# A change to a kernel

A Trainium2 kernel in raw Bass. Each change is traced through the code before it is run; then its result is given, and at the end why.

## The inputs

The reference program's inputs, by name, type and shape:

~~~text
x: float32 [32, 128, 128]
ctx_1024: float32 [32, 120, 128]
fside_BxSxS2_0: float32 [32, 128, 120]
mask_1x1xSxS2_bk0: bool [1, 1, 128, 120]
mask_BxS2_bf0: bool [32, 120]
g_xattn: float32 [2]
g_ffn: float32 [2]
L0_xattn_w_q: float32 [128, 128]
L0_xattn_w_k: float32 [128, 128]
L0_xattn_w_v: float32 [128, 128]
L0_xattn_w_o: float32 [128, 128]
L0_ffn_gate_w: float32 [64, 128]
L0_ffn_gate_b: float32 [64]
L0_ffn_w1: float32 [64, 88, 128]
L0_ffn_w2: float32 [64, 128, 88]
L0_ffn_w3: float32 [64, 88, 128]
L0_ffn_ws1: float32 [176, 128]
L0_ffn_ws2: float32 [128, 176]
L0_ffn_ws3: float32 [176, 128]
L1_xattn_in_proj_weight: float32 [384, 128]
L1_xattn_in_proj_bias: float32 [384]
L1_xattn_out_w: float32 [128, 128]
L1_xattn_out_b: float32 [128]
L1_xattn_head_scales: float32 [16]
L1_ffn_Wr: float32 [128, 8]
L1_ffn_W1: float32 [8, 128, 512]
L1_ffn_b1: float32 [8, 512]
L1_ffn_W2: float32 [8, 512, 128]
L1_ffn_b2: float32 [8, 128]
~~~

## The kernel

This version passes the check below. Parts that the changes do not touch are left out, as marked.

~~~python
from contextlib import ExitStack
import concourse.bass as bass
from concourse import mybir
F32 = mybir.dt.float32
BF16 = mybir.dt.bfloat16
U32 = mybir.dt.uint32
I32 = mybir.dt.int32
U8 = mybir.dt.uint8
ALU = mybir.AluOpType
ACT = mybir.ActivationFunctionType
AX = mybir.AxisListType
B, S, D = 32, 128, 128
KV = 120
H, DK = 16, 8
G = 4
N = B * S
E0, K0, CAP, I0 = 64, 6, 64, 88
SI = 2 * I0
E1, I1 = 8, 512
K1 = N * 2 // E1
# ... lines 21 to 25 left out
AHEAD, BEHIND = 4, 4
LOOP_FROM, LOOP_TO = 8, 28
# ... lines 28 to 39 stand in the diff
            self.eng.wait_ge(self.sem, value)
    def note(self, instruction):
# ... lines 42 to 48 stand in the diff
            self.eng.wait_ge(self.sem, value)
    def end(self):
        assert self.k == self.per_batch, (self.k, self.per_batch)
class Chain(Steps):
    steps, made = None, 0
    def __init__(self, eng):
        super().__init__(eng, Chain.steps, 0, 0)
        self.k = Chain.made
# ... lines 57 to 77 left out
def on(i, offset):
    if isinstance(i, int):
        return i + offset if 0 <= i + offset < B else None
    return i + offset
# ... lines 82 to 93 left out
def setup_block(nc, t, d, sem, ps):
# ... lines 95 to 106 left out
    with nc.Block() as block:
# ... lines 108 to 117 left out
        def _(pe):
            pe.wait_ge(perm_made, 1)
            nc.tensor.matmul(ps[0][:, 0:2], t.perm[:], t.qkvb[:, 0:2], start=True, stop=True).then_inc(permuted, 1)
        @block.gpsimd
        def _(pool):
# ... lines 123 to 134 left out
            nc.gpsimd.affine_select(out=t.qmask4[:], in_=t.qmask4[:], compare_op=ALU.is_ge, fill=0.0, base=DK - 1,
                                    pattern=[[DK, G], [32, G]], channel_multiplier=-1).then_inc(consts_made, 1)
# ... lines 137 to 141 left out
            for tile in (t.same, t.earlier):
                c.then(nc.gpsimd.memset(tile[:], 1.0))
# ... lines 144 to 150 stand in the diff
            c.then(nc.gpsimd.iota(t.iota_t[:], pattern=[[0, 1]], base=0, channel_multiplier=128))
# ... lines 152 to 161 left out
        def _(act):
            act.wait_ge(numbered, 1)
            nc.scalar.activation(t.slotno[:], t.iota_s[:], ACT.Copy).then_inc(slots_made, 1)
            act.wait_ge(loaded, 16 * (8 + len(loads)))
            nc.scalar.activation(t.gate[:], t.graw[:], ACT.Tanh).then_inc(gates, 1)
# ... lines 167 to 190 left out
def attention_block(nc, L, t, d, sem_, ps):
    def sem(name):
        return sem_(f"{name}_{L}")
    ev = Named()
    ev.ctx_loaded = sem("ctx_loaded")
    ev.rows_stored = sem("rows_stored")
    ev.stats1 = sem("stats1")
    ev.rstd1 = sem("rstd1")
    ev.xn = sem("xn")
    ev.xT = sem("xT")
    ev.xTc = sem("xTc")
    ev.qkv = sem("qkv")
    ev.q_kept = sem("q_kept")
    ev.q_heads = sem("q_heads")
    ev.k_kept = sem("k_kept")
    ev.v_kept = sem("v_kept")
    ev.scores = sem("scores")
    ev.mins = sem("mins")
    ev.exped = sem("exped")
    ev.turned = sem("turned")
    ev.pt_dve = sem("pt_dve")
    ev.pt_act = sem("pt_act")
    ev.pv = sem("pv")
    ev.out = sem("out")
    ev.proj = sem("proj")
    ev.resid = sem("resid")
    ev.stats2 = sem("stats2")
    ev.rstd2 = sem("rstd2")
    ev.xn2 = sem("xn2")
    ev.xT2 = sem("xT2")
    ev.xT2c = sem("xT2c")
    ev.logits = sem("logits")
# ... lines 223 to 234 stand in the diff
        ev.sel_kept = sem("sel_kept")
        ev.cleared = sem("choices_cleared")
    else:
        ev.bias_loaded = sem("bias_loaded")
        ev.bias_parts = sem("bias_parts")
        ev.p0 = sem("p0")
        ev.p3 = sem("p3")
        ev.y_loaded = sem("expert_rows_loaded")
        ev.ysum = sem("ysum")
        ev.y_used = sem("y_used")
        ev.outb = sem("outb")
        ev.sums_cleared = sem("sums_cleared")
    wq, wk, wv, wo = t.wqT[L], t.wkT[L], t.wvT[L], t.woT[L]
    sc_w = E0 if L == 0 else E1
    M, PV, TB, SC = ps[0], ps[1], ps[2:4], ps[4:8]
    xT_ps, xT2_ps = M[:, 0:S], M[:, S:2 * S]
    q_ps, k_ps, v_ps = M[:, 0:S], M[:, S:S + KV], M[0:KV, S + KV:S + KV + D]
    lg_ps = M[:, S + KV + D:S + KV + D + sc_w]
# ... lines 253 to 259 stand in the diff
    def heads(bank):
        return bank[:, 0:G * KV].rearrange("p (j k) -> p j k", j=G)
    with nc.Block() as block:
        @block.sync
        def _(sp):
# ... lines 265 to 307 left out
        def _(pe):
# ... lines 309 to 314 left out
            def project(b, u):
                pe.wait_ge(ev.xTc, b + 1)
                pe.wait_ge(ev.ctx_loaded, 16 * (b + 1))
                nc.tensor.matmul(q_ps, wq[:], t.xnT[:, u, :], start=True, stop=True)
                nc.tensor.matmul(k_ps, wk[:], t.ctx[:, u, :], start=True, stop=True)
                nc.tensor.matmul(v_ps, t.ctx[:, u, :], wv[:], start=True, stop=True).then_inc(ev.qkv, 1)
            def logits(b, u):
                router = t.gateT if L == 0 else t.wrT
                nc.tensor.matmul(lg_ps, t.xT2[:, u, :], router[:], start=True, stop=True).then_inc(ev.logits, 1)
            def biases(b, u, r):
                if L == 1:
                    pe.wait_ge(ev.bias_parts, b + 1)
                used(pe, ev.exped, G * (b - 1) + r + 1)
                parts = [t.mask0[:]] if L == 0 else [t.bp[:, u, x, :] for x in range(3)]
# ... lines 329 to 339 stand in the diff
                        if j == G - 1:
# ... lines 341 to 358 stand in the diff
                for out, col in ((pv_ps, None), (sum_ps, t.headcols)):
                    for j in range(G):
                        w = t.Vb[0:KV, v, j, 32 * r:32 * r + 32] if col is None else col[0:KV, r, :]
                        mm = nc.tensor.matmul(out[32 * j:32 * j + 32, :], w,
                                              t.PT[0:KV, r, S * j:S * j + S], start=(r == 0 and col is None),
                                              stop=(r == G - 1), skip_group_check=True)
                mm.then_inc(ev.pv, 1)
            def project_out(b, u):
                pe.wait_ge(ev.out, b + 1)
                nc.tensor.matmul(o_ps, t.oT[:, u, :], wo[:], start=True, stop=True).then_inc(ev.proj, 1)
# ... lines 369 to 414 stand in the diff
            def keep_projections(b, u, v):
                act.wait_ge(ev.qkv, b + 1)
                if on_logits(b) is not None:
                    act.wait_ge(ev.negmax, on_logits(b) + 1)
# ... lines 419 to 430 left out
            def exponentials(b, r):
                act.wait_ge(ev.mins, G * b + r + 1)
                used(act, ev.turned, G * (b - 1) + r + 1)
                for j in range(G):
                    e = nc.scalar.activation(t.P[:, r, j, :], heads(SC[r])[:, j, :], ACT.Exp,
                                             bias=t.mx[:, G * r + j:G * r + j + 1], scale=-1.0)
                e.then_inc(ev.exped, 1)
# ... lines 438 to 451 left out
            def copy_x2(b, u):
# ... lines 453 to 455 left out
                nc.scalar.activation(t.xT2[:, u, :], xT2_ps, ACT.Copy).then_inc(ev.xT2c, 1)
            def router_exp(b, u):
                act.wait_ge(ev.negmax, b + 1)
                used(act, ev.payload, b - 1)
                nc.scalar.activation(t.ex[:, u, 0:sc_w], lg_ps, ACT.Exp, bias=t.negmax[:, u, :],
                                     accum_out=t.exsum[:, u, :]).then_inc(ev.rexp, 1)
# ... lines 462 to 493 stand in the diff
                    c.then(power)
                    power = nc.gpsimd.tensor_tensor(t.rstd[:, k, u, :], t.rstd[:, k, u, :], t.rowany[:], ALU.mult)
                power.then_inc(ready, 1)
                c.end()
            def split_bias(m, u):
                Apart.wait(pool, ev.bias_loaded, 16 * (m + 1))
                Apart.wait(pool, ev.scores, G * (m - 1))
# ... lines 501 to 516 left out
            def expert_sum(m, u):
# ... lines 518 to 520 left out
                half, third = t.yrows[:, u, 0:3 * D], t.yrows[:, u, 3 * D:6 * D]
# ... lines 522 to 526 left out
            def add_out_bias(n):
                Apart.wait(pool, ev.xn, n + 1)
                nc.gpsimd.tensor_tensor(at(t.X, n), at(t.X, n), t.outbg[:], ALU.add).then_inc(ev.outb, 1)
# ... lines 530 to 533 left out
            def keep_xT(p, u):
                Apart.wait(pool, ev.xT2c, p + 1)
# ... lines 536 to 552 stand in the diff
                    rstd(on(i, -1), w, 1, ev.stats2, ev.rstd2, ev.p2)
# ... lines 554 to 557 left out
        def _(dve):
# ... lines 559 to 567 left out
            def norm1(n, u, c):
                dve.wait_ge(ev.stats1, n + 1)
                dve.wait_ge(ev.rstd1, n + 1)
                used(dve, ev.xT, n - 1)
                ve.tensor_scalar(t.xn[:, u, :], at(t.X, n), t.mv[:, 0, u, 0:1], t.rstd[:, 0, u, :],
                                 ALU.subtract, ALU.mult).then_inc(ev.xn, 1)
            def head_min(i, r):
                dve.wait_ge(ev.scores, G * i + r + 1)
                ve.tensor_reduce(t.mx[:, G * r:G * r + G], heads(SC[r]), AX.X, ALU.min).then_inc(ev.mins, 1)
# ... lines 577 to 596 left out
            def residual(p, u):
# ... lines 598 to 600 left out
                ve.scalar_tensor_tensor(at(t.X, p), o_ps, attn_gate, at(t.X, p), ALU.mult,
                                        ALU.add).then_inc(ev.resid, 1)
            def stats2(p, u, c):
                Apart.wait(dve, ev.resid, p + 1)
                stats(p, u, 1, ev.stats2, c)
            def norm2(p, u, v):
                dve.wait_ge(ev.stats2, p + 1)
                dve.wait_ge(ev.rstd2, p + 1)
# ... lines 609 to 620 stand in the diff
            def biased0(p, u, v, c):
                c.settle()
                c.note(ve.tensor_scalar(t.payload[:, v, D:D + E0], t.ex[:, u, :], t.exrec[:], None, ALU.mult))
                c.note(ve.scalar_tensor_tensor(t.biased[:], t.ex[:, u, :], t.exrec[:], t.gb[:], ALU.mult, ALU.add))
            def top0(p, c):
                c.settle(apart=True)
                c.then(ve.max(t.top8[:], t.biased[:]))
                c.note(ve.memset(t.top8[:, K0:8], BIG))
            def mark0(p, c):
                c.settle(apart=True)
                c.note(ve.match_replace(t.marked[:], t.top8[:], t.biased[:], BIG))
            def choose0(p, u, c):
                c.settle()
                used(dve, ev.sel_kept, p - 1)
                ve.tensor_tensor(t.sel[:, u, :], t.marked[:], t.biased[:], ALU.not_equal).then_inc(ev.sel, 1)
# ... lines 636 to 639 left out
            def router1(p, u, v, c):
                c.settle()
                c.then(ve.tensor_scalar(t.payload[:, v, D:PAY1], t.ex[:, u, 0:E1], t.exrec[:], None, ALU.mult))
                dst = t.scores1[:, :, p:p + 1] if isinstance(p, int) else t.scores1[:, :, bass.ds(p, 1)]
# ... lines 644 to 698 stand in the diff
def experts0_block(nc, t, d, sem, ps):
    T4 = 4
    NB = B // T4
# ... lines 702 to 720 left out
    CUM = ps[4:8]
    FIRST = ps[3][:, 0:E0 // 4]
    PICK = ps[5:8]
    Z, Y, TP = ps[4], (ps[5], ps[7]), ps[6]
# ... lines 725 to 740 left out
    with nc.Block() as block:
# ... lines 742 to 892 left out
        def _(dve):
# ... lines 894 to 929 left out
            def count(n):
                dve.wait_ge(l_pick, n + 1)
                for h in range(2):
                    bank = PICK[n % 3][:, 129 * h:129 * h + 129]
                    ve.tensor_scalar(t.place_junk[:, 2 * (n % 3) + h, :], bank[:, 0:128], t.place_rank[:], bank[:, 128:129],
                                     ALU.is_le, ALU.add,
                                     accum_out=t.place_tokf[:, 2 * n + h:2 * n + h + 1]).then_inc(l_counted, 1)
# ... lines 937 to 975 left out
            for g in range(NG):
# ... lines 977 to 984 left out
                ve.tensor_tensor(t.gT[:, g % 2, :], pair(n)[1][0:I0, :], t.silu[:, n % 2, :],
                                 ALU.mult).then_inc(r_u, 1)
                if g + 1 < NB:
                    gated(g + 1, 1)
# ... lines 989 to 1012 stand in the diff
            c = Chain(dve)
            c.note(ve.memset(t.firsts[:], float(N)))
            c.note(ve.memset(t.lasts[:], 0.0))
# ... lines 1016 to 1044 stand in the diff
                                        accum_out=t.cnt[:, h:h + 1]))
                c.note(ve.tensor_scalar(t.eq[:, h, :], t.sT[:, h, :], thr, 0.0, ALU.is_equal, ALU.add,
                                        accum_out=t.cnt2[:, h:h + 1]))
            c.settle()
            ve.memset(t.junk[:, 0, 0:1], 0.0).then_inc(copied, 1)
            ve.memset(t.junk[:, 0, 1:2], 0.0).then_inc(copied, 1)
# ... lines 1051 to 1053 left out
            dve.wait_ge(summed, 2)
# ... lines 1055 to 1065 left out
            ve.memset(t.junk[:, 0, 0:1], 0.0).then_inc(copied, 1)
            dve.wait_ge(summed, 3)
            c.note(ve.tensor_copy(t.first[:], ps[4][:, 0:2]))
            c.then(ve.tensor_tensor(t.last[:], ps[4][:, 0:2], t.cnt3[:], ALU.add))
            c.end()
def experts1_block(nc, t, d, sem, ps):
# ... lines 1072 to 1078 stand in the diff
    ev.counted = sem("moe_counted")
    ev.picked = sem("moe_picked")
    ev.listed = sem("moe_listed")
    ev.placing = sem("moe_placing")
    ev.gathered = [sem(f"moe_gathered{u}") for u in range(2)]
    ev.placed = [sem(f"moe_placed{u}") for u in range(2)]
    ev.turned = sem("moe_turned")
    ev.turned_copied = sem("moe_turned_copied")
    ev.hidden = sem("moe_hidden")
    ev.gelu = sem("moe_gelu")
    ev.out = sem("moe_out")
    ev.scaled = sem("moe_scaled")
    ev.weights = sem("moe_weights")
    ev.sums = [sem(f"moe_sums_loaded{q}") for q in range(PARTS)]
    ev.summed = sem("moe_summed")
    ev.stored = sem("moe_stored")
    ev.v_y = sem("moe_v_y")
    ev.gate_ready = sem("moe_gate_ready")
    HB, Y, TB = ps[0:4], ps[4:6], ps[6:8]
# ... lines 1098 to 1103 stand in the diff
        @block.sync
        def _(sp):
# ... lines 1106 to 1112 left out
                sp.dma_start(t.b2x[:, u, :], d.b2x[e:e + 1, :].rearrange("o d -> (o d)").partition_broadcast(128)
                             ).then_inc(ev.weights, 16)
# ... lines 1115 to 1122 stand in the diff
            load(1)
            for e in range(E1):
                if e + 2 < E1:
                    load(e + 2)
                load_sums(e)
            for q in range(PARTS):
                sp.wait_ge(ev.summed, PARTS * (E1 - 1) + q + 1)
                sp.dma_start(d.out[BP * q:BP * q + BP].rearrange("b p d -> p b d"),
                             t.X[:, BP * q:BP * q + BP, :]).then_inc(ev.stored, 16)
            sp.wait_ge(ev.stored, 16 * PARTS)
        @block.tensor
        def _(pe):
            def pick(e, k, copied=0):
                if k % HALF == 0:
                    pe.wait_ge(ev.oh, 2 * e + k // HALF + 1)
# ... lines 1138 to 1140 left out
                                 start=True, stop=False)
                nc.tensor.matmul(TB[k % 2][:, 0:129], t.oh[:, 128 * k:128 * k + 128], t.counts_lo[:, e, :],
# ... lines 1143 to 1149 stand in the diff
                                                 t.ident[:])
                    mm.then_inc(ev.turned, 1)
            def hidden(e, s):
                if s == 0:
                    pe.wait_ge(ev.weights, 64 * (e + 1))
                pe.wait_ge(ev.turned_copied, 2 * e + s + 1)
                for c in range(C1):
# ... lines 1157 to 1164 stand in the diff
                for k in range(4):
                    if s == 0 and e + 3 < E1:
                        pick(e + 3, 2 * k, 2 * (e + 1) if k == 0 else 0)
                        pick(e + 3, 2 * k + 1, 2 * (e + 1) if k == 0 else 0)
                    for c in range(C1):
                        mm = nc.tensor.matmul(Y[s][:, D * k:D * k + D], t.ge[:, s, c, 128 * k:128 * k + 128],
# ... lines 1171 to 1181 stand in the diff
                hidden(e, 1)
# ... lines 1183 to 1187 left out
        def _(act):
# ... lines 1189 to 1233 left out
        def _(dve):
# ... lines 1235 to 1243 left out
            def ranges(e, half):
                part = slice(512 * half, 512 * half + 512)
                later(dve, ev.picked, NT * (e - 1) + HALF * (half + 1))
                c.then(ve.tensor_scalar(t.oh[:, part], t.slotno[:, part], t.firsts[:, e:e + 1], None, ALU.is_ge))
                ve.scalar_tensor_tensor(t.oh[:, part], t.slotno[:, part], t.lasts[:, e:e + 1], t.oh[:, part], ALU.is_lt,
                                        ALU.mult).then_inc(ev.oh, 1)
            def count(e, half):
                for k in range(HALF * half, HALF * half + HALF):
                    dve.wait_ge(ev.picked, NT * e + k + 1)
                    ve.tensor_scalar(t.junk2[:, k % 2, :], TB[k % 2][:, 0:128], t.rank[:, k:k + 1],
                                     TB[k % 2][:, 128:129], ALU.is_le, ALU.add,
                                     accum_out=t.tokf[:, e % 2, k:k + 1]).then_inc(ev.counted, 1)
            def keep_list(e, half):
                part = slice(HALF * half, HALF * half + HALF)
                dve.wait_ge(ev.counted, NT * e + HALF * (half + 1))
                ve.tensor_copy(t.tokens[:, e, part], t.tokf[:, e % 2, part]).then_inc(ev.listed, 1)
                ve.tensor_scalar(t.sum_rows[:, e, part], t.tokf[:, e % 2, part], float(E1), float(e), ALU.mult,
                                 ALU.add).then_inc(ev.placing, 1)
# ... lines 1262 to 1266 left out
            def scale(e, s):
# ... lines 1268 to 1275 left out
                ve.tensor_tensor(y, y, t.gs[:, e % 2, 4 * s:4 * s + 4].unsqueeze(2).broadcast_to([128, 4, D]),
                                 ALU.mult).then_inc(ev.scaled, 1)
            def add_sums(e):
                for q in range(PARTS):
# ... lines 1280 to 1314 stand in the diff
    d.x = dram["x"]
# ... lines 1316 to 1348 left out
    d.sums = nc.dram_tensor("expert_sums", [B, S, E1 * D], F32, kind="Internal").ap()
# ... lines 1350 to 1352 left out
    with ExitStack() as ctx:
        def sem(name):
            return ctx.enter_context(nc.semaphore(name))
# ... lines 1356 to 1361 stand in the diff
        t.gate = tile(ctx, "gate", [4], F32)
        t.graw = tile(ctx, "graw", [4], F32)
        t.ident = tile(ctx, "ident", [128], F32)
        t.identb = tile(ctx, "identb", [128], BF16)
        t.scores1 = tile(ctx, "scores1", [E1, B], F32)
        t.minus_half = tile(ctx, "minus_half", [1], F32)
        t.XT = tile(ctx, "XT", [B, D], F32)
# ... lines 1369 to 1371 left out
        t.same = tile(ctx, "same", [128], F32)
        t.same_b = tile(ctx, "same_b", [128], BF16)
        t.earlier = tile(ctx, "earlier", [128], F32)
        ps = [ctx.enter_context(nc.psum_tensor(f"bank{k}", [128, 512], F32)) for k in range(8)]
        with ExitStack() as ex0:
# ... lines 1377 to 1418 left out
            t.kept = tile(ex0, "kept", [B], F32, KV)
# ... lines 1420 to 1428 left out
            t.rsum = tile(ex0, "rsum", [S], F32)
# ... lines 1430 to 1436 stand in the diff
            t.exrec = tile(ex0, "exrec", [1], F32)
# ... lines 1438 to 1463 left out
            with ExitStack() as exe:
# ... lines 1465 to 1470 left out
                experts0_block(nc, t, d, sem, ps)
            with ExitStack() as exa:
# ... lines 1473 to 1475 left out
                attention_block(nc, 1, t, d, sem, ps)
# ... lines 1477 to 1487 stand in the diff
            t.cnt3 = tile(ex1, "cnt3", [2], F32)
            t.gt = tile(ex1, "gt", [2, 128], F32)
# ... lines 1490 to 1492 left out
            t.first = tile(ex1, "first", [2], F32)
# ... lines 1494 to 1498 left out
            t.oh = tile(ex1, "oh", [K1], BF16)
            t.junk2 = tile(ex1, "junk2", [2, 128], F32)
# ... lines 1501 to 1506 stand in the diff
            t.y1 = tile(ex1, "y1", [2, 8, D], F32)
            t.gs = tile(ex1, "gs", [2, 8], F32)
# ... lines 1509 to 1512 left out
            choice_block(nc, t, d, sem, ps)
            experts1_block(nc, t, d, sem, ps)
# ... lines 1515 to 1558 left out
~~~

## The check

Each version is built for the chip and then run in the instruction-level simulator with its race detector on. The run must end, and the outputs must be finite and agree with the reference within bounds. A version can fail by a data race, a semaphore race, a deadlock, NaN or inf, wrong values, a read of memory that it has not written, or a refusal by the build. The simulator fills memory that was never written with NaN and refuses most reads of bytes that still belong to an earlier tile. The race detector takes semaphore waits and drains, with what follows from them, as order. Queue order serves between TensorE's matmuls and transposes, except in the row-tile case below; on another engine it does not order a compute instruction's write after an earlier compute instruction's read, whatever the distance. It also counts as data races, when nothing orders them, two engines on one PSUM bank and 32-partition quadrant, reads included; two matmuls from different row tiles of one tiling mode into one bank and quadrant; and two Pool instructions in which different Q7 cores both read or both write the same 16 partitions, the cores being counted from each operand's start partition. A wait on an engine's compute instruction covers its earlier compute instructions. Most reads of SBUF or PSUM bytes last written under another tensor's name are refused, padding included.

## Change 1, to the kernel above

~~~diff
--- before.py
+++ after.py
@@ -28,12 +28,12 @@
 PAY0 = D + 2 * E0
 PAY1 = D + E1
 class Steps:
-    def __init__(self, eng, sem, per_batch, b):
-        self.eng, self.sem, self.per_batch, self.b, self.k = eng, sem, per_batch, b, 0
+    def __init__(self, eng, sem, per_batch, b, base=0):
+        self.eng, self.sem, self.per_batch, self.b, self.k, self.base = eng, sem, per_batch, b, 0, base
     def then(self, instruction, apart=False):
         self.k += 1
         instruction.then_inc(self.sem, 1)
-        value = self.b * self.per_batch + self.k
+        value = self.b * self.per_batch + self.k + self.base
         if apart:
             Apart.wait(self.eng, self.sem, value)
         else:
@@ -42,7 +42,7 @@
         self.k += 1
         instruction.then_inc(self.sem, 1)
     def settle(self, apart=False):
-        value = self.b * self.per_batch + self.k
+        value = self.b * self.per_batch + self.k + self.base
         if apart:
             Apart.wait(self.eng, self.sem, value)
         else:
@@ -144,7 +144,10 @@
                 v = tile[:].rearrange("p (g r) -> p g r", g=4)
                 select(v, ALU.is_ge, 0.0, 0, [[-32, 4], [0, 32]], 1)
                 select(v, ALU.is_ge, 0.0, 31, [[32, 4], [0, 32]], -1)
-            c.then(nc.gpsimd.tensor_copy(t.same_b[:], t.same[:]))
+            c.then(nc.gpsimd.memset(t.same_b[:], 1.0))
+            v = t.same_b[:].rearrange("p (g r) -> p g r", g=E1)
+            select(v, ALU.is_ge, 0.0, 0, [[-16, E1], [0, 16]], 1)
+            select(v, ALU.is_ge, 0.0, 15, [[16, E1], [0, 16]], -1)
             select(t.earlier[:], ALU.is_gt, 0.0, 0, [[1, 128]], -1)
             c.then(nc.gpsimd.iota(t.iota_r[:], pattern=[[128, K1 // 128]], base=0, channel_multiplier=1))
             c.then(nc.gpsimd.tensor_copy(t.rank[:], t.iota_r[:]))
@@ -223,12 +226,8 @@
     ev.negmax = sem("negmax")
     ev.rexp = sem("rexp")
     ev.payload = sem("payload")
-    ev.v0 = sem("v0")
-    ev.v1 = sem("v1")
-    ev.v3 = sem("v3")
-    ev.v4 = sem("v4")
-    ev.p1 = sem("p1")
-    ev.p2 = sem("p2")
+    ev.v0, ev.v1, ev.v4, ev.p1, ev.p2 = t.chains
+    base = (lambda per_batch0: 0) if L == 0 else (lambda per_batch0: B * per_batch0)
     if L == 0:
         ev.xkept = sem("xkept")
         ev.sel = sem("sel")
@@ -253,7 +252,6 @@
     pv_ps, sum_ps, o_ps = PV[:, 0:S], PV[:, S:2 * S], PV[:, 2 * S:2 * S + D]
     attn_gate = t.gate[:, 2 * L:2 * L + 1]
     ffn_gate = t.gate[:, 1:2]
-    EARLY, LATE = ((0, 1), (2, 3)) if L == 0 else ((), (0, 1, 2, 3))
     def used(eng, event, value):
         if not isinstance(value, int) or value > 0:
             eng.wait_ge(event, value)
@@ -329,11 +327,11 @@
                 for x, part in enumerate(parts):
                     nc.tensor.matmul(heads(SC[r]), t.identb[:], part.unsqueeze(1).broadcast_to([S, G, KV]),
                                      start=(x == 0), stop=False)
-            def scores(b, u, groups):
+            def scores(b, u):
                 Apart.wait(pe, ev.q_heads, b + 1)
                 Apart.wait(pe, ev.k_kept, b + 1)
                 for j in range(G):
-                    for r in groups:
+                    for r in range(G):
                         rows = slice(32 * r, 32 * r + 32)
                         mm = nc.tensor.matmul(heads(SC[r])[:, j, :], t.Qm[rows, u, j, :], t.Kf[rows, u, :],
                                               start=False, stop=(j == G - 1))
@@ -341,18 +339,18 @@
                             mm.then_inc(ev.scores, 1)
             def turn(b, r):
                 pe.wait_ge(ev.exped, G * b + r + 1)
-                if r == 0:
-                    used(pe, ev.pt_dve, b)
+                if r < 2:
+                    used(pe, ev.pt_act, 2 * (b - 1) + r + 1)
                 else:
-                    used(pe, ev.pt_act, 3 * b + r - 1)
+                    pe.wait_ge(ev.pt_dve, 2 * b + r - 1)
                 for j in range(G):
                     mm = nc.tensor.transpose(TB[r % 2][0:KV, S * j:S * j + S], t.P[:, r, j, :], t.ident[:])
                 mm.then_inc(ev.turned, 1)
             def values(b, v, r):
-                if r == 2:
-                    pe.wait_ge(ev.pt_dve, b + 1)
+                if r < 2:
+                    pe.wait_ge(ev.pt_dve, 2 * b + r + 1)
                 else:
-                    pe.wait_ge(ev.pt_act, 3 * b + (1, 2, 0, 3)[r])
+                    pe.wait_ge(ev.pt_act, 2 * b + r - 1)
                 if r == 0:
                     used(pe, ev.resid, b)
                     Apart.wait(pe, ev.v_kept, b + 1)
@@ -369,46 +367,44 @@
             def step(i, k):
                 u, w = k % 2, (k + 1) % 2
                 here, before, after = on(i, 0), on(i, -1), on(i, 1)
+                if before is not None:
+                    turn(before, 3)
+                if on(i, -4) is not None:
+                    pe.wait_ge(ev.xT2c, on(i, -4) + 1)
+                if after is not None:
+                    project(after, w)
+                if on(i, -4) is not None:
+                    logits(on(i, -4), u)
+                if before is not None:
+                    values(before, (k + 3) % 4, 0)
+                    values(before, (k + 3) % 4, 1)
+                    values(before, (k + 3) % 4, 2)
                 if here is not None:
-                    biases(here, u, 3)
-                    scores(here, u, LATE)
-                if on(i, 1) is not None:
-                    used(pe, ev.v_kept, on(i, 1) + 1)
+                    turn(here, 0)
+                if after is not None:
+                    biases(after, w, 0)
+                if before is not None:
+                    values(before, (k + 3) % 4, 3)
+                if here is not None:
+                    turn(here, 1)
+                if after is not None:
+                    biases(after, w, 1)
+                    used(pe, ev.v_kept, after + 1)
                 if on(i, -4) is not None:
                     pe.wait_ge(ev.rexp, on(i, -4) + 1)
                 if on(i, 2) is not None:
                     transpose_x(on(i, 2), u)
                 if on(i, -3) is not None:
                     transpose_x2(on(i, -3), (k + 1) % 4)
-                if before is not None:
-                    values(before, (k + 3) % 4, 2)
-                    values(before, (k + 3) % 4, 3)
-                if on(i, -3) is not None:
-                    pe.wait_ge(ev.xT2c, on(i, -3) + 1)
-                if on(i, 2) is not None:
-                    project(on(i, 2), u)
-                if on(i, -3) is not None:
-                    logits(on(i, -3), w)
-                if here is not None:
-                    turn(here, 0)
-                if after is not None:
-                    biases(after, w, 0)
-                if here is not None:
-                    turn(here, 1)
-                if after is not None:
-                    biases(after, w, 1)
-                if before is not None:
-                    project_out(before, w)
                 if here is not None:
                     turn(here, 2)
                 if after is not None:
                     biases(after, w, 2)
-                    if EARLY:
-                        scores(after, w, EARLY)
-                if here is not None:
-                    values(here, k, 0)
-                    values(here, k, 1)
-                    turn(here, 3)
+                if before is not None:
+                    project_out(before, w)
+                if after is not None:
+                    biases(after, w, 3)
+                    scores(after, w)
             pipelined(pe, step)
         @block.scalar
         def _(act):
@@ -462,32 +458,32 @@
             def step(i, k):
                 u, w = k % 2, (k + 1) % 2
                 here = on(i, 0)
+                if on(i, -1) is not None:
+                    keep_turned(on(i, -1), 3)
+                if here is not None:
+                    exponentials(here, 0)
+                    exponentials(here, 1)
+                if on(i, 1) is not None:
+                    keep_projections(on(i, 1), w, (k + 1) % 4)
+                if on(i, -4) is not None:
+                    router_exp(on(i, -4), u)
+                if here is not None:
+                    exponentials(here, 2)
+                    exponentials(here, 3)
+                    keep_turned(here, 2)
                 if on(i, -3) is not None:
                     act.wait_ge(ev.xT2, on(i, -3) + 1)
                 if on(i, 2) is not None:
                     copy_x(on(i, 2), u)
                 if on(i, -3) is not None:
                     copy_x2(on(i, -3), w)
-                if here is not None:
-                    exponentials(here, 0)
-                    exponentials(here, 1)
-                    keep_turned(here, 0)
-                    exponentials(here, 2)
-                    keep_turned(here, 1)
-                    exponentials(here, 3)
-                if on(i, 2) is not None:
-                    keep_projections(on(i, 2), u, (k + 2) % 4)
-                if here is not None:
-                    keep_turned(here, 3)
-                if on(i, -3) is not None:
-                    router_exp(on(i, -3), w)
             pipelined(act, step)
         @block.gpsimd
         def _(pool):
             def rstd(b, u, k, stats, ready, stepsem):
                 Apart.wait(pool, stats, b + 1)
                 queries0 = L == 0 and k == 0
-                c = Steps(pool, stepsem, 2 if queries0 else 1, b)
+                c = Steps(pool, stepsem, 2 if queries0 else 1, b, base(2 if k == 0 else 1))
                 c.then(nc.gpsimd.tensor_scalar(t.rs[:, k, u, :], t.mv[:, k, u, 1:2], EPS, None, ALU.add))
                 power = nc.gpsimd.tensor_tensor(t.rstd[:, k, u, :], t.rs[:, k, u, :], t.minus_half[:], ALU.pow)
                 if queries0:
@@ -536,17 +532,15 @@
                 nc.gpsimd.tensor_copy(at(t.XT, p), t.xT2[:, u, :]).then_inc(ev.xkept, 1)
             def step(i, k):
                 u, w = k % 2, (k + 1) % 2
+                if L == 0 and on(i, -4) is not None:
+                    keep_xT(on(i, -4), u)
+                if L == 1 and on(i, 3) is not None:
+                    expert_sum(on(i, 3), w)
+                if L == 1 and on(i, 2) is not None:
+                    add_out_bias(on(i, 2))
+                    split_bias(on(i, 2), u)
                 if on(i, 1) is not None:
                     head_queries(on(i, 1), w)
-                if L == 0 and on(i, -3) is not None:
-                    keep_xT(on(i, -3), w)
-                if L == 1 and on(i, 2) is not None:
-                    add_out_bias(on(i, 2))
-                if on(i, 3) is not None:
-                    if L == 1:
-                        expert_sum(on(i, 3), w)
-                if L == 1 and on(i, 2) is not None:
-                    split_bias(on(i, 2), u)
                 if on(i, 3) is not None:
                     rstd(on(i, 3), w, 0, ev.stats1, ev.rstd1, ev.p1)
                 if on(i, -1) is not None:
@@ -609,12 +603,9 @@
                 used(dve, ev.rows_stored, 16 * (p - 3))
                 ve.tensor_scalar(t.payload[:, v, 0:D], at(t.X, p), t.mv[:, 1, u, 0:1], t.rstd[:, 1, u, :],
                                  ALU.subtract, ALU.mult).then_inc(ev.xn2, 1)
-            def router_max(p, u, c):
+            def router_max(p, u):
                 dve.wait_ge(ev.logits, p + 1)
-                c.note(ve.tensor_reduce(t.lmax[:], lg_ps, AX.X, ALU.max))
-            def router_negate(p, u, c):
-                c.settle()
-                ve.tensor_scalar(t.negmax[:, u, :], t.lmax[:], -1.0, None, ALU.mult).then_inc(ev.negmax, 1)
+                ve.tensor_reduce(t.negmax[:, u, :], lg_ps, AX.X, ALU.max, negate=True).then_inc(ev.negmax, 1)
             def router_invert(p, u, c):
                 dve.wait_ge(ev.rexp, p + 1)
                 c.note(ve.reciprocal(t.exrec[:], t.exsum[:, u, :]))
@@ -644,55 +635,52 @@
                 ve.tensor_copy(dst.rearrange("p e o -> p (e o)"), t.payload[:, v, D:PAY1]).then_inc(ev.payload, 1)
             def step(i, k):
                 u, w = k % 2, (k + 1) % 2
-                here, before, after = on(i, 0), on(i, -1), on(i, 1)
-                s0 = None if on(i, 3) is None else Steps(dve, ev.v0, 1, on(i, 3))
-                s1 = None if before is None else Steps(dve, ev.v1, 2 if L == 0 else 3, before)
-                s3 = None if on(i, -3) is None else Steps(dve, ev.v3, 1, on(i, -3))
-                s4 = None if on(i, -4) is None else Steps(dve, ev.v4, 6 if L == 0 else 2, on(i, -4))
+                here, before = on(i, 0), on(i, -1)
+                s0 = None if on(i, 3) is None else Steps(dve, ev.v0, 1, on(i, 3), base(1))
+                s1 = None if before is None else Steps(dve, ev.v1, 2 if L == 0 else 3, before, base(2))
+                s4 = None if on(i, -4) is None else Steps(dve, ev.v4, 6 if L == 0 else 2, on(i, -4), base(6))
                 if here is not None:
-                    for r in LATE:
+                    for r in range(G):
                         head_min(here, r)
                 if s4 is not None:
-                    router_invert(on(i, -4), u, s4)
-                if s3 is not None:
-                    router_max(on(i, -3), w, s3)
-                if L == 0 and s4 is not None:
-                    biased0(on(i, -4), u, k, s4)
-                if s3 is not None:
-                    router_negate(on(i, -3), w, s3)
+                    router_max(on(i, -4), u)
+                if here is not None:
+                    keep_turned(here, 0)
                 if s1 is not None:
                     invert_sums(before, w, s1)
-                if L == 0 and s4 is not None:
-                    top0(on(i, -4), s4)
-                if s1 is not None:
-                    normalise(before, w, s1)
-                if L == 0 and s4 is not None:
-                    mark0(on(i, -4), s4)
+                    if L == 1:
+                        normalise(before, w, s1)
                 if s0 is not None:
                     if L == 1:
                         add_experts(on(i, 3), w)
                     stats(on(i, 3), w, 0, ev.stats1, s0)
+                if L == 0 and s1 is not None:
+                    normalise(before, w, s1)
+                if here is not None:
+                    keep_turned(here, 1)
+                if s4 is not None:
+                    router_invert(on(i, -4), u, s4)
+                if on(i, -2) is not None:
+                    norm2(on(i, -2), u, (k + 2) % 4)
                 if L == 0 and s4 is not None:
-                    choose0(on(i, -4), u, s4)
+                    biased0(on(i, -4), u, k, s4)
                 if s1 is not None:
                     residual(before, w)
+                if L == 0 and s4 is not None:
+                    top0(on(i, -4), s4)
+                if s1 is not None:
+                    stats2(before, w, s1)
+                if L == 0 and s4 is not None:
+                    mark0(on(i, -4), s4)
+                if s0 is not None:
+                    norm1(on(i, 3), w, s0)
                 if s4 is not None:
                     if L == 0:
+                        choose0(on(i, -4), u, s4)
                         number0(on(i, -4), u, k, s4)
                     else:
                         router1(on(i, -4), u, k, s4)
-                if s1 is not None:
-                    stats2(before, w, s1)
-                if here is not None:
-                    keep_turned(here, 2)
-                if on(i, -2) is not None:
-                    norm2(on(i, -2), u, (k + 2) % 4)
-                if s0 is not None:
-                    norm1(on(i, 3), w, s0)
-                if after is not None:
-                    for r in EARLY:
-                        head_min(after, r)
-                for c in (s0, s1, s3, s4):
+                for c in (s0, s1, s4):
                     if c is not None:
                         c.end()
             pipelined(dve, step)
@@ -989,24 +977,46 @@
                 scale(g)
             c.end()
 def choice_block(nc, t, d, sem, ps):
-    turned, copied, summed, k_v, k_cnt, k_sum = (sem(f"choice_{x}") for x in (
-        "scores_T", "scores_T_copied", "sums", "bit_step", "bit_counts", "bit_sums"))
-    BIT_STEPS = 5
+    turned, kept, copied, summed, k_v, k_cnt, k_sum, p_step, halves_made, halves_moved = (sem(f"choice_{x}") for x in (
+        "scores_T", "scores_T_kept", "scores_T_copied", "sums", "bits_step", "bits_counts", "bits_sums",
+        "pool_step", "threshold_halves", "threshold_halves_moved"))
     BITS = 30
+    STEPS, STEPS_A_TURN = BITS // 2, 5
     with nc.Block() as block:
         @block.tensor
         def _(pe):
+            every_other = t.scores1[:].rearrange("p e k -> p (e k)")
             for h in range(2):
-                mm = nc.tensor.transpose(ps[0][:, 128 * h:128 * h + 128],
+                mm = nc.tensor.transpose(ps[0][:, 128 * h:128 * h + 128], every_other[:, h:256:2], t.ident[:])
+            mm.then_inc(turned, 1)
+            for h in range(2):
+                mm = nc.tensor.transpose(ps[6][:, 128 * h:128 * h + 128],
                                          t.scores1[:, 4 * h:4 * h + 4, :].rearrange("p e k -> p (e k)"), t.ident[:])
             mm.then_inc(turned, 1)
-            with pe.Fori(0, BITS, BIT_STEPS) as k:
-                for j in range(BIT_STEPS):
-                    pe.wait_ge(k_cnt, 2 * (k + (j + 1)))
-                    nc.tensor.matmul(ps[1][:, 0:2], t.same_b[:], t.cnt_b[:], start=True, stop=True).then_inc(k_sum, 1)
+            with pe.Fori(0, STEPS, STEPS_A_TURN) as k:
+                for j in range(STEPS_A_TURN):
+                    pe.wait_ge(k_cnt, 3 * (k + (j + 1)))
+                    nc.tensor.matmul(ps[1][:, 0:3], t.same_b[:], t.cnt_b[:], start=True, stop=True).then_inc(k_sum, 1)
+            pe.wait_ge(halves_made, 1)
+            pe.wait_ge(p_step, 4)
+            for h in range(2):
+                mm = nc.tensor.matmul(ps[5][:, 2 * h:2 * h + 2], t.to_tiles[:, h, :], t.halves[:], start=True, stop=True)
+            mm.then_inc(halves_moved, 1)
             for n, (weights, counts) in enumerate(((t.same, t.cnt), (t.earlier, t.cnt2), (t.earlier, t.cnt3))):
                 pe.wait_ge(copied, n + 2)
                 nc.tensor.matmul(ps[2 + n][:, 0:2], weights[:], counts[:], start=True, stop=True).then_inc(summed, 1)
+        @block.scalar
+        def _(act):
+            act.wait_ge(turned, 2)
+            nc.scalar.activation(t.sT[:].rearrange("p h q -> p (h q)"), ps[6][:, 0:256], ACT.Copy).then_inc(kept, 1)
+        @block.gpsimd
+        def _(pool):
+            c = Steps(pool, p_step, 0, 0)
+            for h in range(2):
+                c.then(nc.gpsimd.memset(t.to_tiles[:, h, :], 0.0))
+                v = t.to_tiles[:, h, :].rearrange("p (g r) -> p g r", g=4)
+                c.then(nc.gpsimd.affine_select(out=v, in_=v, compare_op=ALU.not_equal, fill=1.0, base=-64 * h,
+                                               pattern=[[-16, 4], [0, 32]], channel_multiplier=1))
         @block.vector
         def _(dve):
             ve = nc.vector
@@ -1016,29 +1026,44 @@
             c.note(ve.tensor_copy(t.counts_hi[:, :, 128:129].rearrange("p e o -> p (e o)"),
                                   t.tile_start[:].broadcast_to([128, E1])))
             c.note(ve.memset(t.counts_lo[:, :, 128:129].rearrange("p e o -> p (e o)"), 0.0))
+            c.note(ve.memset(t.thr16[:], 0))
+            c.note(ve.memset(t.bitu[:], 0))
+            c.note(ve.memset(t.bitf[:], float(2 ** (BITS - 2))))
+            for q in range(3):
+                c.note(ve.memset(t.stepf[:, q:q + 1], float((q + 1) * 2 ** (BITS - 2))))
+            c.settle()
+            c.then(ve.tensor_copy(t.cand[:], t.stepf[:]))
             dve.wait_ge(turned, 1)
-            ve.tensor_copy(t.sT[:], ps[0][:, 0:256].rearrange("p (h q) -> p h q", h=2)).then_inc(copied, 1)
+            ve.tensor_copy(t.s16[:], ps[0][:, 0:256]).then_inc(copied, 1)
             dve.wait_ge(copied, 1)
-            c.note(ve.memset(t.thr[:], 0))
-            c.note(ve.memset(t.bitu[:], 0))
-            c.then(ve.memset(t.bitf[:], float(2 ** (BITS - 1))))
-            c.then(ve.tensor_copy(t.cand[:], t.bitf[:]))
-            def find_bit(k):
-                s = Steps(dve, k_v, 6, k)
-                for h in range(2):
-                    ve.tensor_scalar(t.junk[:, h, :], t.sT[:, h, :], t.cand[:, h:h + 1].bitcast(F32), 0.0,
-                                     ALU.is_ge, ALU.add, accum_out=t.cnt_b[:, h:h + 1]).then_inc(k_cnt, 1)
-                s.note(ve.tensor_tensor(t.thr[:], t.thr[:], t.bitu[:], ALU.bitwise_or))
-                s.then(ve.tensor_scalar(t.nextu[:], t.bitf[:], 0.5, None, ALU.mult))
-                s.then(ve.tensor_tensor(t.nextu[:], t.nextu[:], t.thr[:], ALU.bitwise_or))
+            def find_bits(k):
+                s = Steps(dve, k_v, 8, k)
+                for q in range(3):
+                    ve.tensor_scalar(t.junk16[:, q, :], t.s16[:], t.cand[:, q:q + 1].bitcast(F32), 0.0,
+                                     ALU.is_ge, ALU.add, accum_out=t.cnt_b[:, q:q + 1]).then_inc(k_cnt, 1)
+                s.note(ve.tensor_tensor(t.thr16[:], t.thr16[:], t.bitu[:], ALU.bitwise_or))
+                s.then(ve.tensor_scalar(t.nextu[:], t.stepf[:], 0.25, None, ALU.mult))
+                s.note(ve.tensor_tensor(t.nextu[:], t.nextu[:], t.thr16[:].broadcast_to([128, 3]), ALU.bitwise_or))
+                s.note(ve.tensor_scalar(t.stepf[:], t.stepf[:], 0.25, None, ALU.mult))
                 dve.wait_ge(k_sum, k + 1)
-                s.then(ve.scalar_tensor_tensor(t.bitu[:], ps[1][:, 0:2], float(K1), t.bitf[:], ALU.is_ge, ALU.mult))
-                s.note(ve.tensor_scalar(t.bitf[:], t.bitf[:], 0.5, None, ALU.mult))
-                s.then(ve.tensor_tensor(t.cand[:], t.nextu[:], t.bitu[:], ALU.bitwise_or))
-            with dve.Fori(0, BITS, BIT_STEPS) as first:
-                for j in range(BIT_STEPS):
-                    find_bit(first + j)
-            c.then(ve.tensor_tensor(t.thr[:], t.thr[:], t.bitu[:], ALU.bitwise_or))
+                s.then(ve.tensor_scalar(t.enough[:], ps[1][:, 0:3], float(K1), 0.0, ALU.is_ge, ALU.add,
+                                        accum_out=t.pair[:]))
+                s.then(ve.tensor_scalar(t.bitu[:], t.pair[:], t.bitf[:], None, ALU.mult))
+                s.note(ve.tensor_scalar(t.bitf[:], t.bitf[:], 0.25, None, ALU.mult))
+                s.then(ve.tensor_tensor(t.cand[:], t.nextu[:], t.bitu[:].broadcast_to([128, 3]), ALU.bitwise_or))
+            with dve.Fori(0, STEPS, STEPS_A_TURN) as first:
+                for j in range(STEPS_A_TURN):
+                    find_bits(first + j)
+            c.then(ve.tensor_tensor(t.thr16[:], t.thr16[:], t.bitu[:], ALU.bitwise_or))
+            c.note(ve.tensor_scalar(t.half_u[:, 0:1], t.thr16[:], 15, None, ALU.logical_shift_right))
+            c.then(ve.tensor_scalar(t.half_u[:, 1:2], t.thr16[:], 32767, None, ALU.bitwise_and))
+            ve.tensor_copy(t.halves[:], t.half_u[:]).then_inc(halves_made, 1)
+            dve.wait_ge(halves_moved, 1)
+            moved = ps[5][:, 0:4].rearrange("p (h x) -> p h x", h=2)
+            c.note(ve.tensor_scalar(t.thr[:], moved[:, :, 0:1].rearrange("p h o -> p (h o)"), 32768.0, None, ALU.mult))
+            c.then(ve.tensor_copy(t.thr_lo[:], moved[:, :, 1:2].rearrange("p h o -> p (h o)")))
+            c.then(ve.tensor_tensor(t.thr[:], t.thr[:], t.thr_lo[:], ALU.bitwise_or))
+            dve.wait_ge(kept, 1)
             for h in range(2):
                 thr = t.thr[:, h:h + 1].bitcast(F32)
                 c.note(ve.tensor_scalar(t.gt[:, h, :], t.sT[:, h, :], thr, 0.0, ALU.is_gt, ALU.add,
@@ -1072,7 +1097,7 @@
     NT = K1 // 128
     C1 = I1 // 128
     HALF = NT // 2
-    PARTS = 2
+    PARTS = 4
     BP = B // PARTS
     ev = Named()
     ev.oh = sem("moe_oh")
@@ -1098,6 +1123,8 @@
     def later(eng, event, value):
         if value > 0:
             eng.wait_ge(event, value)
+    def columns(e):
+        return (t.XT, t.XS)[e % 2]
     def gathers(e):
         return 16 * NT * (e // 2 + 1)
     with nc.Block() as block:
@@ -1115,8 +1142,8 @@
             def load_sums(e):
                 sp.wait_ge(ev.placed[e % 2], gathers(e))
                 for q in range(PARTS):
-                    later(sp, ev.summed, PARTS * (e - 1) + q + 1)
-                    sp.dma_start(t.XT[:, BP * q:BP * q + BP, :],
+                    later(sp, ev.summed, PARTS * (e - 2) + q + 1)
+                    sp.dma_start(columns(e)[:, BP * q:BP * q + BP, :],
                                  d.sums[BP * q:BP * q + BP, :, D * e:D * e + D].rearrange("b p d -> p b d")
                                  ).then_inc(ev.sums[q], 16)
             load(0)
@@ -1143,7 +1170,7 @@
                                  start=False, stop=True).then_inc(ev.picked, 1)
             def turn(e):
                 pe.wait_ge(ev.gathered[e % 2], gathers(e))
-                pe.wait_ge(ev.counted, 2 * NT + HALF if e == 0 else min(NT * (e + 3), NT * E1))
+                pe.wait_ge(ev.counted, min(NT * (e + 3), NT * E1))
                 for s in range(2):
                     for k in range(4):
                         mm = nc.tensor.transpose(TB[s][:, 128 * k:128 * k + 128], t.xg[:, e % 2, 4 * s + k, 0:D],
@@ -1157,8 +1184,6 @@
                     later(pe, ev.gelu, 8 * e + 4 * s + c - 3)
                     nc.tensor.matmul(HB[c][:, :], t.w1x[:, e % 2, 128 * c:128 * c + 128],
                                      t.xgT[:, e % 2, 512 * s:512 * s + 512], start=True, stop=True).then_inc(ev.hidden, 1)
-                    if e == 0 and s == 0:
-                        pick(2, HALF + c, 2)
             def out(e, s):
                 pe.wait_ge(ev.gelu, 8 * e + 4 * s + 4)
                 later(pe, ev.scaled, 2 * e + s - 1)
@@ -1171,11 +1196,9 @@
                                               t.w2x[:, e % 2, c, :], start=(c == 0), stop=(c == C1 - 1))
                     if k == 3:
                         mm.then_inc(ev.out, 1)
-            for q in range(2):
+            for q in range(3):
                 for k in range(NT):
                     pick(q, k)
-            for k in range(HALF):
-                pick(2, k)
             turn(0)
             for e in range(E1):
                 hidden(e, 0)
@@ -1280,35 +1303,25 @@
                     part = slice(BP * q, BP * q + BP)
                     dve.wait_ge(ev.sums[q], 16 * (e + 1))
                     later(dve, ev.summed, PARTS * (e - 1) + q + 1)
-                    ve.tensor_tensor(t.X[:, part, :], t.X[:, part, :], t.XT[:, part, :], ALU.add).then_inc(ev.summed, 1)
-            for e in range(2):
+                    ve.tensor_tensor(t.X[:, part, :], t.X[:, part, :], columns(e)[:, part, :], ALU.add).then_inc(ev.summed, 1)
+            def make_list(e):
                 tiles(e)
                 for half in range(2):
                     ranges(e, half)
                     count(e, half)
                     keep_list(e, half)
-            tiles(2)
-            ranges(2, 0)
-            count(2, 0)
-            keep_list(2, 0)
-            ranges(2, 1)
-            for e in range(3, E1):
-                tiles(e)
+            for e in range(3):
+                make_list(e)
             for e in range(E1):
-                if e == 0:
-                    count(2, 1)
-                    keep_list(2, 1)
                 gates(e)
                 if e + 3 < E1:
-                    for half in range(2):
-                        ranges(e + 3, half)
-                        count(e + 3, half)
-                        keep_list(e + 3, half)
+                    make_list(e + 3)
                 scale(e, 0)
                 scale(e, 1)
-                if e >= 1:
+                if 1 <= e < E1 - 2:
                     add_sums(e - 1)
-            add_sums(E1 - 1)
+            for e in range(E1 - 3, E1):
+                add_sums(e)
             c.end()
 def flamingo_kernel(nc, **dram):
     d = Named()
@@ -1356,6 +1369,7 @@
         t = Named()
         Apart.set_up = sem("set_up")
         Chain.steps, Chain.made = sem("vector_chain"), 0
+        t.chains = [sem(f"{x}_chain") for x in ("stats1", "normalise", "router", "rstd1", "rstd2")]
         def tile(where, name, shape, dt, partitions=128):
             return where.enter_context(nc.sbuf_tensor(name, [partitions] + shape, dt))
         t.X = tile(ctx, "X", [B, D], F32)
@@ -1430,7 +1444,6 @@
             t.oT = tile(ex0, "oT", [2, S], F32)
             t.payload = tile(ex0, "payload", [4, PAY0], F32)
             t.xT2 = tile(ex0, "xT2", [2, D], F32)
-            t.lmax = tile(ex0, "lmax", [1], F32)
             t.negmax = tile(ex0, "negmax", [2, 1], F32)
             t.ex = tile(ex0, "ex", [2, E0], F32)
             t.exsum = tile(ex0, "exsum", [2, 1], F32)
@@ -1477,11 +1490,21 @@
         with ExitStack() as ex1:
             t.sT = tile(ex1, "sT", [2, 128], F32)
             t.thr = tile(ex1, "thr", [2], U32)
-            t.bitf = tile(ex1, "bitf", [2], F32)
-            t.bitu = tile(ex1, "bitu", [2], U32)
-            t.nextu = tile(ex1, "nextu", [2], U32)
-            t.cnt_b = tile(ex1, "cnt_b", [2], BF16)
-            t.cand = tile(ex1, "cand", [2], U32)
+            t.thr_lo = tile(ex1, "thr_lo", [2], U32)
+            t.thr16 = tile(ex1, "thr16", [1], U32)
+            t.s16 = tile(ex1, "s16", [256], F32)
+            t.junk16 = tile(ex1, "junk16", [3, 256], F32)
+            t.bitf = tile(ex1, "bitf", [1], F32)
+            t.stepf = tile(ex1, "stepf", [3], F32)
+            t.bitu = tile(ex1, "bitu", [1], U32)
+            t.nextu = tile(ex1, "nextu", [3], U32)
+            t.enough = tile(ex1, "enough", [3], F32)
+            t.pair = tile(ex1, "pair", [1], F32)
+            t.cnt_b = tile(ex1, "cnt_b", [3], BF16)
+            t.cand = tile(ex1, "cand", [3], U32)
+            t.half_u = tile(ex1, "half_u", [2], U32)
+            t.halves = tile(ex1, "halves", [2], F32)
+            t.to_tiles = tile(ex1, "to_tiles", [2, 128], F32)
             t.junk = tile(ex1, "junk", [2, 128], F32)
             t.cnt = tile(ex1, "cnt", [2], F32)
             t.cnt2 = tile(ex1, "cnt2", [2], F32)
@@ -1501,6 +1524,7 @@
             t.tokf = tile(ex1, "tokf", [2, 8], F32)
             t.tokens = tile(ex1, "tokens", [E1, K1 // 128], U32)
             t.sum_rows = tile(ex1, "sum_rows", [E1, K1 // 128], U32)
+            t.XS = tile(ex1, "XS", [B, D], F32)
             t.xg = tile(ex1, "xg", [2, 8, PAY1], F32)
             t.xgT = tile(ex1, "xgT", [2, K1], F32)
             t.ge = tile(ex1, "ge", [2, 4, 512], F32)
~~~

### Trace

1. Hunks in order.
   - `Steps` gains `base`.
   - Setup: `t.same_b` becomes blocks of 16.
   - Attention: the five chain semaphores come from `t.chains` with `base`; `v3` goes; EARLY/LATE go.
   - PE: `scores` covers all r; the waits in `turn` and `values` change; the steps are reordered, with `project` at i+1 and `logits` at i-4.
   - ACT, Pool and DVE steps are reordered. `router_max` writes `t.negmax` with `negate=True`.
   - `choice_block`: two bits a step on `t.s16`, banks 0, 1, 5, 6, and new ACT and Pool bodies.
   - `experts1_block`: PARTS 2 to 4, sums alternate between `t.XT` and `t.XS`, picks and lists regrouped, `add_sums` later.
   - Allocations: `lmax` goes; chains, choice tiles and `XS` come.

2. Do the shared chains keep their values? Layer 0 leaves `v0` at 32, `v1` at 64, `v4` at 192, `p1` at 64 and `p2` at 32. Layer 1 uses base(1)=32, base(2)=64, base(6)=192, base(2)=64, base(1)=32. These agree. `v4` in layer 0 counts invert 1, biased0 2, top0 2, mark0 1, which makes 6; in layer 1 it counts 1+1=2. Semaphores: 12 go, 5+4+2 come, so the total falls by one.

3. PT counts. ACT keeps (b,2) in step b and (b,3) in step b+1, so `pt_act` reads 2b+1 and then 2b+2. DVE keeps 0 and 1, so `pt_dve` reads 2b+1 and 2b+2. `values` waits 2b+r+1 for r<2 and 2b+r-1 otherwise, giving 2b+1 and 2b+2. `turn(b,0)` reuses TB[0] after (b-1,2): 2(b-1)+1. `turn(b,2)` follows (b,0): 2b+1. For b=0 the first two are skipped by `used`. All match.

4. Bank 0. In step i, PE waits xT2c for i-4, then projects i+1 over the xT and xT2 columns and writes the logits. DVE reads them; ACT's `keep_projections` waits negmax through `on_logits`, whose distance (i+1 to i-4, five) equals the old i+2 to i-3. PE waits v_kept and rexp before transposing. At i=31, `after` is None, and v_kept 32 was waited at step 30. No two engines overlap on the bank as far as printed lines show.

5. Can the reordered steps lock?
   - PE turn(i-1,3) needs exponentials of step i-1.
   - ACT's first act, keep_turned(i-1,3), needs that turn.
   - DVE keep(i,0) needs turn(i,0), which needs only `pt_act` from step i-1.
   - values(i-1,3) needs keep_turned(i-1,3).
   - normalise gives `out`, and project_out follows turn(i,2), which needs keep(i,0).
   - residual follows project_out; the next values(i,0) waits resid.
   
   No cycle is found. The SP body is left out.

6. Write after read on DVE. `biased0` overwrites `t.biased` after choose0 of the previous batch; its `c.settle()` waits router_invert, issued later than that choose0, so it is covered. `t.negmax[u]` is rewritten only after logits(p), which PE issues after the rexp wait of p-1. `t.mx` is rewritten after scores(i+1), which follows biases' waits on exped of i. In early layer 0 steps without s4, stats(i+4) follows keep_turned(i+1,0), whose wait passes through head_min(i+1,0), issued after stats2(i-1).

7. `choice_block` mapping. Column 2q+h has expert q//16, matching the 16-blocks of `same_b`. Counts reach 256, exact in bf16. k=0: cand = 1, 2, 3 times 2^28; `pair` counts how many reach K1; bitu = pair*2^28. k=14: step 1. PE waits 3, 6, ..., 45, and DVE makes 45 increments. `find_bits` has notes and thens: 1 thr16, 2 nextu, 3 or, 4 stepf, 5 enough, 6 bitu, 7 bitf, 8 cand. Eight agrees.

8. Threshold move. `to_tiles` is 1 where p = 64h+16g, the first partition of expert 4h+g; the output partition (g, r) is the `sT` row. The halves are below 2^15 and rejoin by multiplying by 32768 and an or. Pool makes 4 steps and PE waits `p_step` 4. ACT writes `sT` and DVE waits `kept`. Bank 6 is read by ACT only, and bank 5 by DVE after `halves_moved`. `cnt_b` is rewritten after k_sum. Closed.

9. Expert lists. PE picks 0, 1 and 2 fully, and `turn(0)` waits counted 24, which three `make_list` calls supply before `gates(0)`. `tiles(e+3)` now precedes `ranges`, whose `oh` increments gate the picks. The body of `tiles` is left out. `add_sums` runs for 0..4 in the loop, then 5, 6, 7, each once.

10. Sums buffers. load_sums(e) waits `later(sp, ev.summed, PARTS * (e - 2) + q + 1)`. For e=2, q=0 that is 1, so XT part 0 of expert 0 has been added. The buffers themselves are safe against overwriting.

11. Are the semaphores safe too? `ev.sums[q]` is indexed by q alone, and both buffers' loads raise it by 16. For e=0: waits `placed[0]`, then DMA to XT, `sums[0]` += 16. For e=1: the value is 4*(-1)+0+1 = -3, so there is no wait; the DMA goes to XS and raises the same `sums[0]`. The old constant gave PARTS*(e-1)+q+1 = 1 for e=1, q=0, which held the second load behind the addition, itself behind `sums[q] >= 16`.

12. Does another wait order load 0 before load 1? SP waits `placed[1]`, the scatter of expert 1, which needs that expert's rows. DVE issues scale(1,0) and scale(1,1) before add_sums(0), so nothing printed there passes through `dve.wait_ge(ev.sums[q], 16)`. load(3), between the two on SP, has its waits in left-out lines; the printed parts give it no reason to wait for sums. Issue order on SP is not completion order: section "Why a DMA increments its semaphore by 16 and not by 1" of the Trainium skill's DMA page says two DMAs in flight on one semaphore can meet a wait before the first has landed.

13. A middle trip: load_sums(4) needs summed of expert 2, while load 3 may be in flight; add_sums(3) waits 64, which load 3 and load 4 can fill together. The last: load 7 needs summed of 5, with load 6 outstanding. Each wait of add_sums(e) for e=0..6 can be met by different increments. A matching data race on XT would be the consequence; the ambiguous wait is its cause.

14. Remaining: XS adds 16 KiB in a scope whose attention tiles are gone. The total cannot be formed. `t.XS` is first written by DMA.

15. Weighing: attention and choice counts close. The fault is the shared `ev.sums[q]` with two loads in flight, present by ordering whatever the timing. The forecast is a semaphore race at the sums loads. Left-out waits in `load` or the Pool's placing are the main route to a pass.

Verdict before the run: it fails with a semaphore race (chance of passing: 17 in 100).

### Result

The version failed with a semaphore race.

~~~text
SemaphoreRace: SP (I-11304) increments semaphore 247:moe_sums_loaded0 from 16 to 32 and is not ordered after DVE (I-12998)'s wait for it >= 16, which can be met by SP (I-11293) (incremented it to 16) and also by this update: on hardware the wait may pass after either.
~~~

## Trying a fix

Step 11 found it: SP I-11293 (16) and I-11304 (32) are the q=0 loads of experts 0 and 1 on `moe_sums_loaded0`; DVE I-12998 waits for 16. Each buffer needs its own semaphores. Two parts sharing one, waited in full, keep the number at four.

~~~diff
--- before.py
+++ after.py
@@ -1146,5 +1146,5 @@
                     sp.dma_start(columns(e)[:, BP * q:BP * q + BP, :],
                                  d.sums[BP * q:BP * q + BP, :, D * e:D * e + D].rearrange("b p d -> p b d")
-                                 ).then_inc(ev.sums[q], 16)
+                                 ).then_inc(ev.sums[2 * (e % 2) + q // 2], 16)
             load(0)
             load(1)
@@ -1302,5 +1302,5 @@
                 for q in range(PARTS):
                     part = slice(BP * q, BP * q + BP)
-                    dve.wait_ge(ev.sums[q], 16 * (e + 1))
+                    dve.wait_ge(ev.sums[2 * (e % 2) + q // 2], 32 * (e // 2 + 1))
                     later(dve, ev.summed, PARTS * (e - 1) + q + 1)
                     ve.tensor_tensor(t.X[:, part, :], t.X[:, part, :], columns(e)[:, part, :], ALU.add).then_inc(ev.summed, 1)
~~~

Each semaphore gets 32 per load of its buffer, and the wait asks for all of it. The load of e+2 follows `summed` of e, so it follows both counted increments, even where the wait for the pair's second part is still to come. Tiles and semaphore count stay unchanged, which matters with number 247 already used. Unprinted waits in `load` or Pool's placing, or a fault hidden behind this stop, remain the risk. Chance of passing: 84 in 100.

The patched version passed the check.

The run confirms that one semaphore per buffer and pair of parts removes the race; the patched version was not run on a chip. It cures the fault and keeps both loads in flight, but the first addition of a pair now also waits for the second part's load. "Each buffer needs its own semaphores" is too strong: the old guard distance closed it too, at the cost of that overlap.

## Why change 1 failed

The message names an increment that breaks the deciding rule: an increment that a wait did not count, but by which it can also be met, has to be ordered after that wait, or after the increments that it counted. The Trainium skill's DMA page gives the hazard behind it: two DMAs in flight on one semaphore can fill a count between them before the first has fully landed, and stale reads were observed on trn2. Before the change, `PARTS * (e - 1) + q + 1` held each load behind the previous addition. A chip could therefore add stale columns; not run.

The trace in hindsight. The forecast was right. Step 11 decided it; step 12 found no other printed order between the two loads. One detail of step 5 is false: `turn(i,0)` does not need only `pt_act` from step i-1, for it also waits `pe.wait_ge(ev.exped, G * b + r + 1)`, which ACT's `exponentials(i,0)` of the same step must meet. Those follow `keep_turned(i-1,3)` on ACT and need DVE's `head_min(i,0)`, issued before keep(i,0), so this adds no cycle. Steps 4 and 5 rested in part on the left-out `on_logits` and SP body, step 9 on the left-out `tiles`, and step 12 on left-out waits in `load`. The result settles the doubt of step 12: nothing left out ordered the loads. The data race of step 13 is the same fault's consequence and is not reported; the check finds neither in the patched version.

To carry over. When a second buffer relaxes the wait that held back the next DMA, check whether the loads still share a completion semaphore. Each wait on it must pass only after its own load has landed. One semaphore per slot in flight gives that, and so does one shared by loads whose waits count all of their increments, or a wait before the next issue.
